# A change to a kernel

A Trainium2 kernel in raw Bass. Each change is traced through the code before it is run; then its result is given, and at the end why.

## The inputs

From the reference program:

~~~python
kernel_name = 'mk_hybrid_d1_jaxref_r8_c68f3c'
~~~

The reference program's inputs, by name, type and shape:

~~~text
L0_attn_a_x: float32 [4, 512, 128]
L0_attn_a_norm_w: float32 [2, 128]
L0_attn_a_in_proj_w: float32 [2, 512, 128]
L0_attn_a_conv_w: float32 [2, 256, 4]
L0_attn_a_conv_b: float32 [2, 256]
L0_attn_a_x_proj_w: float32 [2, 40, 256]
L0_attn_a_dt_w: float32 [2, 256, 8]
L0_attn_a_dt_b: float32 [2, 256]
L0_attn_a_A_log: float32 [2, 256, 16]
L0_attn_a_Dp: float32 [2, 256]
L0_attn_a_out_w: float32 [2, 128, 256]
L0_attn_b_Wq: float32 [128, 64]
L0_attn_b_Wk: float32 [128, 64]
L0_attn_b_Wg1: float32 [128, 16]
L0_attn_b_Wg2: float32 [16, 64]
L0_attn_b_Wv: float32 [128, 128]
L0_attn_b_Wg: float32 [128, 128]
L0_attn_b_bg: float32 [128]
L0_attn_b_Wo: float32 [128, 128]
L0_ffn_gate_w: float32 [8, 128]
L0_ffn_w1: float32 [8, 128, 512]
L0_ffn_b1: float32 [8, 512]
L0_ffn_w2: float32 [8, 512, 128]
L0_ffn_b2: float32 [8, 128]
~~~

## The kernel

This version passes the check below. Parts that the changes do not touch are left out, as marked.

~~~python
from contextlib import ExitStack
import numpy as np
import concourse.bass as bass
from concourse import mybir
P = 128
D = 128
B, SEQ = 4, 512
TOK = B * SEQ
NCH = 4
CH = TOK // NCH
LAYERS = 2
HALVES = 2
NST = 16
DTR = 8
KCONV = 4
BETA = 0.6
QTOK = 1024
SPAN = 64
UNITS = TOK // SPAN
UPB = SEQ // SPAN
GRP = 4
EXP, DFF, CAP = 8, 512, 320
SLOTS = EXP * CAP
NBLK = TOK // P
ST = SLOTS // P
GS = 4
NT = 3
FJ = DFF // P
HEADS, DK, DV = 16, 4, 8
GT = HEADS * DK * DV // P
EPS = 1e-5
FAR = 4096.0
# ... lines 33 to 35 left out
ALU = mybir.AluOpType
ACT = mybir.ActivationFunctionType
AX = mybir.AxisListType
SM = {}
_at = 0
for _name, _n in (("conv_w", LAYERS * HALVES * KCONV), ("conv_b", LAYERS * HALVES), ("dt_b", LAYERS * HALVES),
                  ("dp", LAYERS * HALVES), ("norm_w", LAYERS), ("a_log", LAYERS * HALVES * NST),
                  ("b1", EXP * FJ), ("bg", 1), ("gate", EXP)):
    SM[_name] = _at
    _at += _n
SMALL = _at
C_ID, C_AVG, C_AVG8, C_TRI, C_ONE, C_RAMP, C_EBASE, C_MASK, C_IOTA, C_CENTRE = range(10)
NCONST = 10
XW = 3 * 2 * NST + DTR
GQ, GK, GV, GG, GO, GG1, GEND = 0, 512, 1024, 1536, 1664, 1792, 1808
NORMS = [(True, None), (False, 0), (False, 1), (True, None), (True, None)]
def pieces(e):
    a = e * CAP
    out = []
    while a < (e + 1) * CAP:
        n = min(P - a % P, (e + 1) * CAP - a)
        out.append((a // P, a % P, n, a - e * CAP))
        a += n
    return out
def centred_before(k):
    return sum(c for c, _ in NORMS[:k])
def build(nc, io):
    with ExitStack() as ctx:
        def sb(name, shape, dt=F32):
            return ctx.enter_context(nc.sbuf_tensor(name, shape, dt))
        sems = {}
        def sem(name):
            if name not in sems:
                sems[name] = ctx.enter_context(nc.semaphore(name))
            return sems[name]
        X = sb("X", [P, TOK])
        F = sb("F", [P, 8 * TOK])
        BIG = sb("BIG", [P, 12 * TOK])
        STK = sb("STK", [P, TOK], BF16)
        SEL = sb("SEL", [P, NST, P], BF16)
        AUX = sb("AUX", [P, TOK])
        WIN = sb("WIN", [P, LAYERS, 4 * P])
        XPW = sb("XPW", [P, LAYERS, HALVES, XW])
        DTW = sb("DTW", [P, LAYERS, HALVES * P])
        WOUT = sb("WOUT", [P, LAYERS, HALVES, P])
        SMT = sb("SMT", [P, SMALL])
        CST = sb("CST", [P, NCONST, P])
        NEGA = sb("NEGA", [P, LAYERS * HALVES, NST])
        RTS = sb("RTS", [P, 9, NBLK])
        IDX = sb("IDX", [P, ST], U32)
        A0 = sb("A0", [P, HALVES * NST * (UNITS + 1)])
        PS = ctx.enter_context(nc.psum_tensor("PS", [P, 8, CH], F32))
# ... lines 88 to 91 left out
        RT = AUX[:, 0:10 * P].rearrange("p (i d) -> p i d", d=P)
        def tile(k):
            return BIG[:, (4 + k) * TOK:(5 + k) * TOK]
        XN = tile(7)
        def small(name, k=0):
            return SMT[:, SM[name] + k:SM[name] + k + 1]
        def ch(ap, c):
            return ap[:, c * CH:(c + 1) * CH]
        def flat(ap):
            return ap.rearrange("p a b -> p (a b)")
# ... lines 102 to 105 left out
        Y = u
        def slot(par, k):
            return BIG[:, (9 * par + k) * 1024:(9 * par + k + 1) * 1024].rearrange("p (m t) -> p m t", m=HALVES)
        def xpad(par):
            return BIG[:, (9 * par + 7) * 1024:(9 * par + 7) * 1024 + HALVES * (SEQ + 3)].rearrange(
                "p (m t) -> p m t", m=HALVES)
        def split_rest(par):
            return slot(par, 6)[0:96, 0, :]
        def split_mid(par):
            return slot(par, 5)[0:96, 0, :].bitcast(BF16)[:, 0:CH]
        def b_rows(par):
            return slot(par, 5)[0:NST, 1, :]
        def rank(par):
            return slot(par, 6)[:, 1, :]
# ... lines 120 to 143 left out
        centred = tile(4)
        sq_moe = tile(5)
        B2R = STK[:, :].bitcast(F32).rearrange("p (e d) -> p e d", e=EXP)
        GC = F[:, 8192:8192 + 2 * GT * P + HEADS * DK]
        GW = F[:, 9472:9472 + GEND]
        RED = GC[:, 0:GT * P].rearrange("p (g m) -> p g m", g=GT)
        SPR = GC[:, GT * P:2 * GT * P].rearrange("p (g m) -> p g m", g=GT)
        WG2 = GC[:, 2 * GT * P:2 * GT * P + HEADS * DK]
        token_dram = [nc.dram_tensor(f"tokens{k}", (TOK, D), F32, kind="Internal").ap() for k in (0, 1)]
        result_dram = [nc.dram_tensor(f"results{k}", (TOK, D), F32, kind="Internal").ap() for k in (0, 1)]
        def norm_input(k, c):
            if k == 0:
                return [(sem("x_loaded"), 16)]
            if k == 1:
                return [(sem("norm_out"), c + 1)]
            if k == 2:
                return [(sem("outproj_added"), c + 1)]
            if k == 3:
                return [(sem("moe_added"), c + 1)]
            return [(sem("o_copied"), c // 2 + 1)]
        def norm_buffers(k):
            src = tile(6) if k == 4 else X[:, :]
            dst = X[:, :] if k == 0 else (tile(6) if k == 4 else XN[:, :])
            t = {1: 4, 2: 0}.get(k, 3)
            return src, dst, tile(t), tile(t + 1), tile(t + 2)
        def norm_pe(pe, k):
            src, _, _, sq, _ = norm_buffers(k)
            avg = CST[:, C_AVG8, :] if k == 4 else avg_all
            if NORMS[k][0]:
                for c in range(NCH):
                    for s, v in norm_input(k, c):
                        pe.wait_ge(s, v)
                    pe.matmul(PS[:, c, :], avg, ch(src, c), start=True, stop=True).then_inc(sem("mean_ps"), 1)
            for c in range(NCH):
                pe.wait_ge(sem("squared"), NCH * k + c + 1)
                pe.matmul(PS[:, 4 + c, :], avg, ch(sq, c), start=True, stop=True).then_inc(sem("var_ps"), 1)
        def norm_act(act, k):
            src, _, xc, sq, rs = norm_buffers(k)
            for c in range(NCH):
                if NORMS[k][0]:
                    act.wait_ge(sem("centred"), NCH * centred_before(k) + c + 1)
                    a = xc
                else:
                    for s, v in norm_input(k, c):
                        act.wait_ge(s, v)
                    a = src
                nc.scalar.activation(ch(sq, c), ch(a, c), ACT.Square).then_inc(sem("squared"), 1)
            for c in range(NCH):
                act.wait_ge(sem("var_ps"), NCH * k + c + 1)
                nc.scalar.activation(ch(rs, c), PS[:, 4 + c, :], ACT.Ln, bias=eps_col).then_inc(sem("log_var"), 1)
            for c in range(NCH):
                act.wait_ge(sem("log_var"), NCH * k + c + 1)
                nc.scalar.activation(ch(rs, c), ch(rs, c), ACT.Exp, scale=-0.5).then_inc(sem("rstd"), 1)
        def norm_dve(dve, k):
            src, dst, xc, _, rs = norm_buffers(k)
            centre, w = NORMS[k]
            if centre:
                for c in range(NCH):
                    dve.wait_ge(sem("mean_ps"), NCH * centred_before(k) + c + 1)
                    nc.vector.tensor_tensor(ch(xc, c), ch(src, c), PS[:, c, :], ALU.subtract).then_inc(sem("centred"), 1)
            for c in range(NCH):
                dve.wait_ge(sem("rstd"), NCH * k + c + 1)
                if centre:
                    dve.wait_ge(sem("centred"), NCH * centred_before(k) + c + 1)
                    nc.vector.tensor_tensor(ch(dst, c), ch(xc, c), ch(rs, c), ALU.mult).then_inc(sem("norm_out"), 1)
                else:
                    nc.vector.scalar_tensor_tensor(out=ch(dst, c), in0=ch(src, c), scalar=small("norm_w", w),
                                                   in1=ch(rs, c), op0=ALU.mult, op1=ALU.mult).then_inc(sem("norm_out"), 1)
        def rows_until(k, h):
            return NT * EXP * k + sum(1 for e in range(EXP) for tl, _, _, _ in pieces(e) if tl <= h)
        def norm_done(k, c=NCH - 1):
            return NCH * k + c + 1
        eps_tile = sb("EPSC", [P, 2])
        eps_col = eps_tile[:, 0:1]
        block = ctx.enter_context(nc.Block())
        @block.sync
        def _(sp):
            sp.dma_start(CST[:, :, :], io["consts"]).then_inc(sem("consts_loaded"), 16)
            sp.dma_start(X[:, :], io["x"]).then_inc(sem("x_loaded"), 16)
            sp.dma_start(SMT[:, :], io["small"]).then_inc(sem("small_loaded"), 16)
            sp.dma_start(WIN[:, :, :], io["w_in"]).then_inc(sem("mamba_loaded"), 16)
            sp.dma_start(XPW[:, :, :, :], io["w_x"]).then_inc(sem("mamba_loaded"), 16)
            sp.dma_start(DTW[96:96 + DTR + 1, :, :], io["w_dt"]).then_inc(sem("mamba_loaded"), 16)
            sp.dma_start(WOUT[:, :, :, :], io["w_out"]).then_inc(sem("mamba_loaded"), 16)
            sp.dma_start(F[0:96, 0:NST * P], io["sel"]).then_inc(sem("sel_loaded"), 16)
            sp.wait_ge(sem("zeros"), 1)
            for k in (0, 1):
                sp.dma_start(result_dram[k].rearrange("(p r) d -> p (r d)", p=P),
                             F[:, 6144:6144 + TOK]).then_inc(sem("results_zeroed"), 16)
            for L in range(LAYERS):
                sp.wait_ge(sem("z_ps"), HALVES * NCH * (L + 1))
                for k in (0, 1):
                    sp.dma_start(rbm[k][SPAN:P, :], io["momentum"]).then_inc(sem("momentum_rows"), 16)
            sp.wait_ge(sem("gated"), LAYERS * UNITS)
            sp.wait_ge(sem("state1"), LAYERS * UNITS)
            sp.dma_start(XN[:, :], io["x"]).then_inc(sem("x_again"), 16)
            sp.dma_start(W1[:, :, :], io["w1"]).then_inc(sem("experts_loaded"), 16)
            sp.dma_start(W2[:, :, :, :], io["w2"]).then_inc(sem("experts_loaded"), 16)
            sp.dma_start(flat(B2R), io["b2"]).then_inc(sem("b2_loaded"), 16)
            for k in (0, 1):
                for c in range(NCH):
                    sp.wait_ge(sem("token_rows"), NBLK * k + 4 * (c + 1))
                    sp.dma_start(token_dram[k][c * CH:(c + 1) * CH, :].rearrange("(j p) d -> p j d", p=P),
                                 xtok[:, 4 * c:4 * c + 4, :]).then_inc(sem("tokens_stored"), 16)
                sp.wait_ge(sem("scattered"), 16 * ST * (k + 1))
                for c in range(NCH):
                    sp.dma_start(fetched[:, 4 * c:4 * c + 4, :],
                                 result_dram[k][c * CH:(c + 1) * CH, :].rearrange("(j p) d -> p j d", p=P)
                                 ).then_inc(sem(f"fetched{c}"), 16)
                if k == 0:
                    sp.dma_start(GW, io["w_gla"]).then_inc(sem("gla_loaded"), 16)
                    sp.dma_start(GC, io["gla_consts"]).then_inc(sem("gla_loaded"), 16)
            for c in range(NCH):
                sp.wait_ge(sem("moe_added"), NCH + c + 1)
                sp.dma_start(io["out"][:, c * CH:(c + 1) * CH], ch(X[:, :], c)).then_inc(sem("out_stored"), 16)
            sp.wait_ge(sem("tokens_stored"), 16 * NCH * 2)
            sp.wait_ge(sem("results_zeroed"), 32)
            sp.wait_ge(sem("scattered"), 16 * ST * 2)
            sp.wait_ge(sem("out_stored"), 16 * NCH)
# ... lines 263 to 270 left out
                    pool.wait_ge(sem("norm_out"), norm_done(0))
# ... lines 272 to 283 left out
                def split(c):
                    q = NCH * L + c
                    pool.wait_ge(sem("split_rest"), q + 1)
                    rest, mid = split_rest(c % 2), split_mid(c % 2)
                    part = slice(c * CH, (c + 1) * CH)
                    nc.gpsimd.tensor_copy(mid, rest).then_inc(sem("split_mid"), 1)
                    pool.wait_ge(sem("split_mid"), q + 1)
                    nc.gpsimd.tensor_copy(STK[32:64, part], mid[32:64, :]).then_inc(sem("split_done"), 1)
                    pool.wait_ge(sem("split_done"), 2 * q + 1)
                    nc.gpsimd.tensor_tensor(STK[64:96, part], rest[64:96, :], mid[64:96, :], ALU.subtract).then_inc(sem("split_done"), 1)
                    pool.wait_ge(sem("split_done"), 2 * q + 2)
                def sp_rest(c):
                    part = slice(c * CH, (c + 1) * CH)
                    pool.wait_ge(sem("sp_low"), NCH * L + c + 1)
                    pool.wait_ge(sem("sp_max"), NCH * L + c + 1)
                    nc.gpsimd.tensor_tensor(above[:, :, part], above[:, :, part], delta[:, :, part], ALU.subtract).then_inc(sem("sp_rest"), 1)
# ... lines 300 to 306 left out
                def inputs_of(s, base):
                    if not (isinstance(base, int) and base + s < 2):
                        pool.wait_ge(sem("ut_ps"), U0 + base + s - 1)
                    at = (base + s) * SPAN
                    sl = slice(at, at + SPAN) if isinstance(at, int) else bass.ds(at, SPAN)
                    nc.gpsimd.tensor_tensor(us[s % 2], delta[:, :, sl], xs[:, :, sl], ALU.mult).then_inc(sem("us_ready"), 1)
                def rows_of_b(s, base):
                    if not (isinstance(base, int) and base + s < 2):
                        pool.wait_ge(sem("v1_ps"), U0 + base + s - 1)
                        pool.wait_ge(sem("ut_ps"), U0 + base + s)
                    row = bt[:, base + s, :] if isinstance(base, int) else bt[:, bass.ds(base + s, 1), :].rearrange("p a n -> p (a n)")
                    nc.gpsimd.tensor_tensor(rbm[s % 2][0:SPAN, :].rearrange("p (n t) -> p n t", n=NST),
                                            CST[0:SPAN, C_MASK, 0:SPAN].unsqueeze(1).to_broadcast([SPAN, NST, SPAN]),
                                            row.unsqueeze(2).to_broadcast([SPAN, NST, SPAN]),
                                            ALU.mult).then_inc(sem("rb_ready"), 1)
                def fold(s, base):
                    p = prod[s % 2]
                    pool.wait_ge(sem("readout"), U0 + base + s + 1)
                    for h in (8, 4):
                        nc.gpsimd.tensor_tensor(p[:, :, 0:h, :], p[:, :, 0:h, :], p[:, :, h:2 * h, :], ALU.add
                                                ).then_inc(sem("folded"), 1)
                        if h == 8:
                            pool.wait_ge(sem("folded"), 2 * (U0 + base + s) + 1)
                def pool_slot(s, base, more=True):
                    if more:
                        inputs_of(s + 2, base)
                        rows_of_b(s + 2, base)
                    if not (isinstance(base, int) and base + s == 0):
                        fold(s - 1, base)
# ... lines 336 to 372 left out
        def _(act):
            chain = [0]
            def link(ins):
                chain[0] += 1
                ins.then_inc(sem("act_chain"), 1)
                act.wait_ge(sem("act_chain"), chain[0])
# ... lines 379 to 383 left out
            for L in range(LAYERS):
# ... lines 385 to 389 left out
                def inner_out(c):
                    q = NCH * L + c
                    for m in range(HALVES):
                        act.wait_ge(sem("inner_ps"), HALVES * q + m + 1)
                        if c >= 2:
                            act.wait_ge(sem("conv_done"), q - 1)
                        nc.scalar.activation(xpad(c % 2)[:, m, KCONV - 1:], PS[:, m, :], ACT.Copy).then_inc(sem("xb_out"), 1)
                def gate_out(c):
                    for m in range(HALVES):
                        act.wait_ge(sem("z_ps"), HALVES * (NCH * L + c) + m + 1)
                        nc.scalar.activation(ch(zs[:, m, :], c), PS[:, HALVES + m, :], ACT.Silu).then_inc(sem("z_out"), 1)
                def conv_out(c):
                    act.wait_ge(sem("conv_done"), NCH * L + c + 1)
                    nc.scalar.activation(xs[:, :, c * CH:(c + 1) * CH], slot(c % 2, 0), ACT.Silu).then_inc(sem("xs_ready"), 1)
                def small_out(c):
                    q = NCH * L + c
                    act.wait_ge(sem("xproj_ps"), q + 1)
                    nc.scalar.activation(rank(c % 2)[96:96 + DTR, :], PS[96:96 + DTR, 4, :], ACT.Copy).then_inc(sem("rank_ready"), 1)
                    nc.scalar.activation(b_rows(c % 2), PS[0:NST, 4, :], ACT.Copy).then_inc(sem("b_rows"), 1)
                def bt_out(c):
                    q = NCH * L + c
                    act.wait_ge(sem("bt_ps"), q + 1)
                    nc.scalar.activation(flat(bt[:, UPB * c:UPB * (c + 1), :]), PS[0:SPAN, 5, 0:UPB * NST], ACT.Copy
                                         ).then_inc(sem("bt_ready"), 1)
                def sp_abs(c):
                    act.wait_ge(sem("dt_ps"), NCH * L + c + 1)
                    nc.scalar.activation(delta[:, :, c * CH:(c + 1) * CH], PS[:, 6:8, :], ACT.Abs).then_inc(sem("sp_abs"), 1)
                def sp_max(c):
                    nc.scalar.activation(above[:, :, c * CH:(c + 1) * CH], PS[:, 6:8, :], ACT.Relu).then_inc(sem("sp_max"), 1)
                def sp_exp(c):
                    part = slice(c * CH, (c + 1) * CH)
                    act.wait_ge(sem("sp_abs"), NCH * L + c + 1)
                    nc.scalar.activation(delta[:, :, part], delta[:, :, part], ACT.Exp, scale=-1.0).then_inc(sem("sp_e"), 1)
                def skip_out(c):
                    act.wait_ge(sem("xs_ready"), NCH * L + c + 1)
                    for m in range(HALVES):
                        nc.scalar.activation(Y[:, m, c * CH:(c + 1) * CH], xs[:, m, c * CH:(c + 1) * CH], ACT.Copy,
                                             scale=small("dp", HALVES * L + m)).then_inc(sem("dx_ready"), 1)
# ... lines 428 to 453 left out
                def decays(gpar, part, tok0):
                    for j in range(8):
                        m, n = divmod(8 * part + j, NST)
                        sl = slice(tok0, tok0 + GRP * SPAN) if isinstance(tok0, int) else bass.ds(tok0, GRP * SPAN)
                        ins = nc.scalar.activation(
                            dec[gpar][:, m, :, n, 1:SPAN],
                            delta[:, m, sl].rearrange("p (j t) -> p j t", j=GRP)[:, :, 1:SPAN],
                            ACT.Exp, scale=NEGA[:, HALVES * L + m, n:n + 1])
                    if part == GRP - 1:
                        ins.then_inc(sem("decays_ready"), 1)
                def act_slot(s, base, group=True, turned=True):
                    if turned:
                        act.wait_ge(sem("ut_ps"), U0 + base + s + 3)
                        act.wait_ge(sem("v1_ps"), U0 + base + s + 1)
                        nc.scalar.activation(ut[s % 2][0:SPAN + NST, :], PS[0:SPAN + NST, 6, 0:256], ACT.Copy).then_inc(sem("ut_out"), 1)
                    if group:
                        g = s // GRP + 1
                        if s % GRP == 0 and not (isinstance(base, int) and base + s < GRP):
                            act.wait_ge(sem("state1"), U0 + base + s)
                        decays(g % 2, s % GRP, base * SPAN + g * GRP * SPAN)
                act.wait_ge(sem("zero_set"), 2)
                for part in range(GRP):
# ... lines 476 to 481 left out
                    if part == 2:
                        act.wait_ge(sem("dec_zeroed"), 2 * L + 2)
                        act.wait_ge(sem("a0_arg"), L + 1)
                        nc.scalar.activation(a0[:, :, :, 0:UNITS], a0[:, :, :, 0:UNITS], ACT.Exp).then_inc(sem("a0_exp"), 1)
                act_slot(0, 0)
                act_slot(1, 0)
# ... lines 488 to 491 left out
                    act_slot(s, UNITS - UPB, s < GRP, s + 2 < UPB)
            def moe(k):
                for c in range(NCH):
                    act.wait_ge(sem("centred_ps"), NCH * k + c + 1)
                    nc.scalar.activation(ch(sq_moe, c), PS[:, c, :], ACT.Square).then_inc(sem("moe_squared"), 1)
                act.wait_ge(sem("token_var_ps"), k + 1)
                nc.scalar.activation(RTS[:, 8, :], PS[:, 1, 256:256 + NBLK], ACT.Sqrt, bias=eps_col).then_inc(sem("token_std"), 1)
                act.wait_ge(sem("token_rstd"), k + 1)
                for t in range(NBLK):
                    act.wait_ge(sem("rows_ps"), NCH * k + t // 4 + 1)
                    nc.scalar.activation(xtok[:, t, :], PS[:, 4 + t // 4, t % 4 * P:(t % 4 + 1) * P], ACT.Copy,
                                         scale=RTS[:, 8, t:t + 1]).then_inc(sem("token_rows"), 1)
                act.wait_ge(sem("shifted"), k + 1)
                nc.scalar.activation(RT[:, 1, :], RT[:, 0, :], ACT.Exp).then_inc(sem("route_exp"), 1)
                for e in range(EXP):
                    for j in range(FJ):
                        act.wait_ge(sem("hid_ps"), FJ * (EXP * k + e) + j + 1)
                        if e >= 2 and j == 0:
                            act.wait_ge(sem("rows_made"), NT * (EXP * k + e - 1))
                        nc.scalar.activation(hid[e % 2][:, j, :], PS[:, 2 + j, 0:CAP], ACT.Relu,
                                             bias=small("b1", FJ * e + j)).then_inc(sem("hidden"), 1)
            moe(0)
            norm_act(act, 3)
            act.wait_ge(sem("gla_loaded"), 32)
            act.wait_ge(sem("rank16_ps"), 2)
            nc.scalar.activation(tile(5)[0:16, 0:QTOK], flat(PS[0:16, 0:2, :]), ACT.Copy).then_inc(sem("rank16"), 1)
            act.wait_ge(sem("kg_ps"), NCH)
            gates = tile(0)[:, 0:QTOK]
            link(nc.scalar.activation(gates, flat(PS[:, 4:6, :]), ACT.Abs))
            link(nc.scalar.activation(gates, gates, ACT.Exp, scale=-1.0))
            nc.scalar.activation(tile(1)[:, 0:QTOK], gates, ACT.Ln, bias=1.0).then_inc(sem("kg_log"), 1)
            def copy_o(th):
                act.wait_ge(sem("o_part"), GT * (th + 1))
                nc.scalar.activation(tile(6)[:, th * QTOK:(th + 1) * QTOK], flat(PS[:, 6:8, :]), ACT.Copy
                                     ).then_inc(sem("o_copied"), 1)
            def copy_v(i):
                act.wait_ge(sem("v_ps"), i + 1)
                if i >= 2:
                    act.wait_ge(sem("kv_done"), i - 1)
                nc.scalar.activation(zs[:, 0, (i % 2) * QTOK:(i % 2 + 1) * QTOK], flat(PS[:, 2:4, :]), ACT.Copy
                                     ).then_inc(sem("v_out"), 1)
            copy_v(0)
            act.wait_ge(sem("log_gate"), 1)
            nc.scalar.activation(gates, tile(2)[:, 0:QTOK], ACT.Exp, scale=1.0 / 16).then_inc(sem("gla_decay"), 1)
            copy_v(1)
            for c in range(NCH):
                act.wait_ge(sem("gate_ps"), c + 1)
                nc.scalar.activation(ch(xs[:, 0, :], c), PS[:, 6 + c % 2, :], ACT.Silu, bias=small("bg")).then_inc(sem("gate_out"), 1)
            for i in range(2 * GT):
                if i >= 2:
# ... lines 542 to 548 left out
        def _(dve):
            chain = [0]
            def link(ins):
                chain[0] += 1
                ins.then_inc(sem("dve_chain"), 1)
                dve.wait_ge(sem("dve_chain"), chain[0])
# ... lines 555 to 558 left out
            for L in range(LAYERS):
                norm_dve(dve, 1 + L)
                def sp_low(c):
                    q = NCH * L + c
                    part = slice(c * CH, (c + 1) * CH)
                    dve.wait_ge(sem("sp_e"), q + 1)
                    nc.vector.tensor_scalar(one_e[:, :, part], delta[:, :, part], 1.0, None, ALU.add).then_inc(sem("sp_u"), 1)
                    dve.wait_ge(sem("sp_u"), q + 1)
                    nc.vector.scalar_tensor_tensor(out=delta[:, :, part], in0=one_e[:, :, part], scalar=-1.0, in1=delta[:, :, part],
                                                   op0=ALU.add, op1=ALU.subtract).then_inc(sem("sp_low"), 1)
# ... lines 569 to 627 left out
                def dve_slot(s, base, groups):
# ... lines 629 to 646 left out
                    nc.vector.tensor_tensor(prod[par].rearrange("p m n t -> p m (n t)"), state.rearrange("p m n t -> p m (n t)"),
                                            flat(PS[:, 4:6, :]).unsqueeze(1).to_broadcast([P, HALVES, NST * SPAN]),
                                            ALU.mult).then_inc(sem("readout"), 1)
                    if not (isinstance(base, int) and base + s < 2):
                        gate(s - 2, base)
                def gate(s, base):
                    dve.wait_ge(sem("y_ps"), U0 + base + s + 1)
                    at = (base + s) * SPAN
                    sl = slice(at, at + SPAN) if isinstance(at, int) else bass.ds(at, SPAN)
                    nc.vector.tensor_tensor(Y[:, :, sl], PS[:, 7, 0:2 * SPAN].rearrange("p (m t) -> p m t", m=HALVES), zs[:, :, sl],
                                            ALU.mult).then_inc(sem("gated"), 1)
                dve_slot(0, 0, 0)
                dve_slot(1, 0, 0)
# ... lines 660 to 664 left out
                def add_projected(c):
                    dve.wait_ge(sem("outproj_ps"), NCH * L + c + 1)
                    nc.vector.tensor_tensor(ch(X[:, :], c), ch(X[:, :], c), PS[:, c, :], ALU.add).then_inc(sem("outproj_added"), 1)
                add_projected(0)
                gate(UPB - 2, UNITS - UPB)
# ... lines 670 to 675 left out
            for c in range(NCH):
                nc.vector.tensor_tensor(ch(X[:, :], c), ch(X[:, :], c), ch(XN, c), ALU.add).then_inc(sem("stream_added"), 1)
            def by_block(ap):
                return ap.rearrange("p (b e) -> p b e", e=EXP)
            def over(ap):
                return ap.unsqueeze(2).to_broadcast([P, NBLK, EXP])
            def moe(k):
                for c in range(NCH):
                    dve.wait_ge(sem("moe_squared"), NCH * k + c + 1)
                    nc.vector.tensor_copy(ch(centred, c), PS[:, c, :]).then_inc(sem("moe_centred"), 1)
                R = [RT[:, i, :] for i in range(10)]
                S = [RTS[:, i, :] for i in range(8)]
                dve.wait_ge(sem("token_std"), k + 1)
                nc.vector.reciprocal(RTS[:, 8, :], RTS[:, 8, :]).then_inc(sem("token_rstd"), 1)
                dve.wait_ge(sem("token_rstd"), k + 1)
                dve.wait_ge(sem("logits_ps"), k + 1)
                lg = R[9]
                link(nc.vector.tensor_tensor(by_block(lg), by_block(PS[:, 0, 0:P]), over(RTS[:, 8, :]), ALU.mult))
                link(nc.vector.tensor_reduce(S[0], by_block(lg), AX.X, ALU.max))
                nc.vector.tensor_tensor(by_block(R[0]), by_block(lg), over(S[0]), ALU.subtract).then_inc(sem("shifted"), 1)
                dve.wait_ge(sem("shifted"), k + 1)
                link(nc.vector.scalar_tensor_tensor(out=R[2], in0=R[0], scalar=0.0, in1=CST[:, C_RAMP, :],
                                                    op0=ALU.is_equal, op1=ALU.mult))
                link(nc.vector.tensor_reduce(S[1], by_block(R[2]), AX.X, ALU.max))
                nc.vector.tensor_tensor(by_block(R[3]), by_block(R[2]), over(S[1]), ALU.is_equal).then_inc(sem("chosen"), 1)
                dve.wait_ge(sem("counts_ps"), k + 1)
                tot = by_block(PS[:, 2, 0:P]).rearrange("p b e -> p e b")
                link(nc.vector.tensor_copy(R[4].rearrange("p (e b) -> p e b", b=NBLK), tot))
                link(nc.vector.memset(R[5], 1.0))
                link(nc.vector.memset(R[5].rearrange("p (e b) -> p e b", b=NBLK)[:, :, 0:1], 0.0))
                link(nc.vector.tensor_tensor_scan(R[6], R[5], R[4], 0.0, ALU.mult, ALU.add))
                link(nc.vector.tensor_tensor(R[6], R[6], R[4], ALU.subtract))
# ... lines 708 to 717 left out
                link(nc.vector.tensor_scalar(S[1], S[6], 1.0 / P, None, ALU.mult))
                dve.wait_ge(sem("route_exp"), k + 1)
                link(nc.vector.tensor_reduce(S[7], by_block(R[1]), AX.X, ALU.add))
                link(nc.vector.tensor_tensor(passed, S[1].unsqueeze(2).to_broadcast([P, NBLK, ST + 1]),
# ... lines 722 to 732 left out
                link(nc.vector.scalar_tensor_tensor(out=R[6][:, 0:ST], in0=PS[:, 3, 0:ST], scalar=64.0, in1=R[6][:, 0:ST],
                                                    op0=ALU.mult, op1=ALU.add))
                nc.vector.tensor_scalar(IDX[:, :], R[6][:, 0:ST], FAR, None, ALU.add).then_inc(sem("indices_ready"), 1)
                link(nc.vector.reciprocal(S[3], S[7]))
                link(nc.vector.tensor_tensor(S[7], S[3], S[5], ALU.mult))
                for t in range(NBLK):
                    nc.vector.tensor_scalar(diag[:, t, :], ident, S[7][:, t:t + 1], None, ALU.mult).then_inc(sem("diagonals"), 1)
                def turned(g):
                    dve.wait_ge(sem("disp_ps"), ST // GS * k + g + 1)
                    nc.vector.tensor_copy(xdisp[:, g * CH:(g + 1) * CH], PS[:, g % 2, :]).then_inc(sem("dispatched"), 1)
                turned(0)
                turned(1)
# ... lines 745 to 751 left out
            def made(k, e):
                if k == 0 and e == 0:
                    dve.wait_ge(sem("b2_loaded"), 16)
                dve.wait_ge(sem("rows2_ps"), EXP * k + e + 1)
                for i, (h, a, n, _) in enumerate(pieces(e)):
                    nc.vector.tensor_tensor(rows_out[a:a + n, h, :], PS[a:a + n, 6 + e % 2, i * P:(i + 1) * P],
                                            B2R[a:a + n, e, :], ALU.add).then_inc(sem("rows_made"), 1)
            moe(0)
            norm_dve(dve, 3)
            dve.wait_ge(sem("rank16_ps"), NCH)
            nc.vector.tensor_copy(tile(5)[0:16, QTOK:TOK], flat(PS[0:16, 2:4, :])).then_inc(sem("rank16"), 1)
            dve.wait_ge(sem("kg_log"), 1)
            nc.vector.scalar_tensor_tensor(out=tile(2)[:, 0:QTOK], in0=flat(PS[:, 4:6, :]), scalar=0.0,
                                           in1=tile(1)[:, 0:QTOK], op0=ALU.min, op1=ALU.subtract).then_inc(sem("log_gate"), 1)
            dve.wait_ge(sem("gla_decay"), 1)
            nc.vector.memset(tile(0)[:, 0:QTOK:SEQ], 0.0).then_inc(sem("gla_decay0"), 1)
            for i in range(2 * GT):
                vt = zs[:, 0, (i % 2) * QTOK:(i % 2 + 1) * QTOK]
# ... lines 770 to 774 left out
                nc.vector.scalar_tensor_tensor(out=kv, in0=flat(PS[:, 0:2, :]), scalar=DK ** -0.5, in1=vt,
                                               op0=ALU.mult, op1=ALU.mult).then_inc(sem("kv_done"), 1)
                dve.wait_ge(sem("decay_ps"), i + 1)
                dve.wait_ge(sem("kv_done"), i + 1)
                nc.vector.tensor_tensor_scan(st, flat(PS[:, 4:6, :]), kv, 0.0, ALU.mult, ALU.add).then_inc(sem("gla_state"), 1)
                dve.wait_ge(sem("q_ps"), i + 1)
                dve.wait_ge(sem("gla_state"), i + 1)
                if i >= 2:
                    dve.wait_ge(sem("o_part"), i - 1)
                nc.vector.tensor_tensor(out, st, flat(PS[:, 0:2, :]), ALU.mult).then_inc(sem("qs_done"), 1)
            norm_dve(dve, 4)
            dve.wait_ge(sem("gate_out"), NCH)
            dve.wait_ge(sem("norm_out"), norm_done(4))
            for c in range(NCH):
                nc.vector.tensor_tensor(ch(xs[:, 1, :], c), ch(tile(6), c), ch(xs[:, 0, :], c), ALU.mult).then_inc(sem("o_gated"), 1)
            for c in range(NCH):
                dve.wait_ge(sem("attn_ps"), c + 1)
                nc.vector.tensor_tensor(ch(X[:, :], c), ch(X[:, :], c), PS[:, c, :], ALU.add).then_inc(sem("attn_added"), 1)
            moe(1)
        @block.tensor
        def _(pe):
            def mm(out, lhsT, rhs, start=True, stop=True):
                return nc.tensor.matmul(out, lhsT, rhs, start=start, stop=stop)
            pe.wait_ge(sem("consts_loaded"), 16)
            norm_pe(pe, 0)
            for L in range(LAYERS):
                norm_pe(pe, 1 + L)
                if L == 0:
                    pe.wait_ge(sem("mamba_loaded"), 64)
                def in_proj(c, part):
                    q = NCH * L + c
                    pe.wait_ge(sem("norm_out"), norm_done(1 + L, c))
                    for m in range(HALVES):
                        if c > 0:
                            pe.wait_ge(sem("z_out" if part else "xb_out"), HALVES * (q - 1) + m + 1)
                        k = HALVES * part + m
                        mm(PS[:, k, :], WIN[:, L, k * P:(k + 1) * P], ch(XN, c)).then_inc(sem("z_ps" if part else "inner_ps"), 1)
                def x_proj(c):
                    q = NCH * L + c
                    part = slice(c * CH, (c + 1) * CH)
                    pe.wait_ge(sem("xs_ready"), q + 1)
                    if c:
                        pe.wait_ge(sem("rank_ready"), q)
                        pe.wait_ge(sem("split_rest"), q)
                        pe.wait_ge(sem("bt_ready"), q)
                    for m in range(HALVES):
                        ins = mm(PS[0:XW, 4, :], XPW[:, L, m, :], xs[:, m, part], m == 0, m == HALVES - 1)
                    ins.then_inc(sem("xproj_ps"), 1)
# ... lines 823 to 866 left out
                def sum_y(s, base):
                    pe.wait_ge(sem("folded"), 2 * (U0 + base + s) + 2)
                    if not (isinstance(base, int) and base + s == 0):
                        pe.wait_ge(sem("gated"), U0 + base + s)
                    at = (base + s) * SPAN
                    sl = slice(at, at + SPAN) if isinstance(at, int) else bass.ds(at, SPAN)
                    mm(PS[:, 7, 0:2 * SPAN], ident, Y[:, :, sl], True, False)
                    for n in range(4):
                        ins = mm(PS[:, 7, 0:2 * SPAN], ident, prod[s % 2][:, :, n, :], False, n == 3)
                    ins.then_inc(sem("y_ps"), 1)
                def out_proj(c):
                    pe.wait_ge(sem("gated"), U0 + UPB * (c + 1))
                    for m in range(HALVES):
                        ins = mm(PS[:, c, :], WOUT[:, L, m, :], Y[:, m, c * CH:(c + 1) * CH], m == 0, m == HALVES - 1)
                    ins.then_inc(sem("outproj_ps"), 1)
# ... lines 882 to 925 left out
            def moe(k):
                for c in range(NCH):
                    pe.wait_ge(sem("stream_added" if k == 0 else "attn_added"), c + 1)
                    mm(PS[:, c, :], CST[:, C_CENTRE, :], ch(X[:, :], c)).then_inc(sem("centred_ps"), 1)
                pe.wait_ge(sem("moe_centred"), NCH * (k + 1))
                for t in range(NBLK):
                    ins = mm(PS[:, 1, 256 + t:257 + t], sq_moe[:, t * P:(t + 1) * P], CST[:, C_AVG, 0:1])
                ins.then_inc(sem("token_var_ps"), 1)
                for t in range(NBLK):
                    ins = mm(PS[:, 0, EXP * t:EXP * (t + 1)], centred[:, t * P:(t + 1) * P],
                             SMT[:, SM["gate"]:SM["gate"] + EXP])
                ins.then_inc(sem("logits_ps"), 1)
                for c in range(NCH):
                    for t in range(4):
                        ins = nc.tensor.transpose(PS[:, 4 + c, t * P:(t + 1) * P],
                                                  centred[:, (4 * c + t) * P:(4 * c + t + 1) * P], ident)
                    ins.then_inc(sem("rows_ps"), 1)
                pe.wait_ge(sem("chosen"), k + 1)
                mm(PS[:, 1, 0:P], CST[:, C_TRI, :], RT[:, 3, :])
                mm(PS[:, 2, 0:P], CST[:, C_ONE, :], RT[:, 3, :]).then_inc(sem("counts_ps"), 1)
                for t in range(NBLK):
                    pe.wait_ge(sem("row_hot"), NBLK * k + t + 1)
                    ins = mm(PS[:, 3, 0:2 * ST], row_hot[:, t, :], tile_hot[:, t].rearrange("p i h -> p (i h)"),
                             t == 0, t == NBLK - 1)
                ins.then_inc(sem("index_ps"), 1)
                pe.wait_ge(sem("indices_ready"), k + 1)
                pe.wait_ge(sem("token_rows"), NBLK * (k + 1))
                if k == 0:
                    pe.wait_ge(sem("experts_loaded"), 32)
                def turn_rows(g):
                    pe.wait_ge(sem(f"gathered{g}"), 16 * GS * (k + 1))
                    if g >= 2:
                        pe.wait_ge(sem("dispatched"), ST // GS * k + g - 1)
                    for i in range(GS):
                        ins = nc.tensor.transpose(PS[:, g % 2, i * P:(i + 1) * P], rows_in[:, GS * g + i, :], ident)
                    ins.then_inc(sem("disp_ps"), 1)
                def first_layer(e):
                    pe.wait_ge(sem("dispatched"), ST // GS * k + ((e + 1) * CAP + CH - 1) // CH)
                    for j in range(FJ):
                        if e:
                            pe.wait_ge(sem("hidden"), FJ * (EXP * k + e - 1) + j + 1)
                        mm(PS[:, 2 + j, 0:CAP], W1[:, e, j * P:(j + 1) * P], xdisp[:, e * CAP:(e + 1) * CAP]
                           ).then_inc(sem("hid_ps"), 1)
                def second_layer(e):
                    pe.wait_ge(sem("hidden"), FJ * (EXP * k + e + 1))
                    if e >= 2:
                        pe.wait_ge(sem("rows_made"), NT * (EXP * k + e - 1))
                    for i, (_, a, n, s0) in enumerate(pieces(e)):
                        for j in range(FJ):
                            ins = mm(PS[a:a + n, 6 + e % 2, i * P:(i + 1) * P], hid[e % 2][:, j, s0:s0 + n], W2[:, e, j, :],
                                     j == 0, j == FJ - 1)
                    ins.then_inc(sem("rows2_ps"), 1)
# ... lines 978 to 996 left out
                pe.wait_ge(sem("norm_out"), norm_done(3, c))
                mm(PS[0:16, c, :], GW[:, GG1:GG1 + 16], ch(XN[:, :], c)).then_inc(sem("rank16_ps"), 1)
            pe.wait_ge(sem("norm_out"), norm_done(3))
            def gate(c):
                mm(PS[:, 6 + c % 2, :], GW[:, GG:GG + P], ch(XN[:, :], c)).then_inc(sem("gate_ps"), 1)
# ... lines 1002 to 1007 left out
            def part(i, bank, w0):
                th, g = divmod(i, GT)
                for j in range(2):
                    a = th * QTOK + j * CH
                    ins = mm(PS[:, bank + j, :], GW[:, w0 + g * P:w0 + (g + 1) * P], XN[:, a:a + CH])
                return ins
            def values(i):
                if i:
                    pe.wait_ge(sem("v_out"), i)
                part(i, 2, GV).then_inc(sem("v_ps"), 1)
            def keys(i):
                if i:
                    pe.wait_ge(sem("qs_done"), i)
                part(i, 0, GK).then_inc(sem("k_ps"), 1)
            def decay(i):
                th, g = divmod(i, GT)
                if i:
                    pe.wait_ge(sem("gla_state"), i)
                for j in range(2):
                    ins = mm(PS[:, 4 + j, :], SPR[th * kr:(th + 1) * kr, g, :],
                             tile(0)[th * kr:(th + 1) * kr, j * CH:(j + 1) * CH])
                ins.then_inc(sem("decay_ps"), 1)
            def read_out(i):
                th, g = divmod(i, GT)
                pe.wait_ge(sem("qs_done"), i + 1)
                if i == GT:
                    pe.wait_ge(sem("o_copied"), 1)
                for j in range(2):
                    ins = nc.tensor.matmul(PS[:, 6 + j, :], RED[:, g, :],
                                           tile(2)[:, (i % 2) * QTOK + j * CH:(i % 2) * QTOK + (j + 1) * CH],
                                           start=g == 0, stop=g == GT - 1)
                ins.then_inc(sem("o_part"), 1)
# ... lines 1040 to 1058 left out
            for c in range(NCH):
                pe.wait_ge(sem("o_gated"), c + 1)
                mm(PS[:, c, :], GW[:, GO:GO + P], ch(xs[:, 1, :], c)).then_inc(sem("attn_ps"), 1)
            moe(1)
_SHAPES = {
# ... lines 1064 to 1068 left out
def _constants():
# ... lines 1070 to 1077 left out
    lag = i[None, :SPAN] - i[:SPAN, None]
    c[:SPAN, C_MASK, :SPAN] = np.where(lag >= 0, BETA ** np.maximum(lag, 0).astype(np.float64), 0.0)
    momentum = np.eye(NST)[:, :, None] * BETA ** (1.0 + np.arange(SPAN))
    c[:, C_EBASE] = (i % EXP) * CAP - 1
    c[:, C_IOTA] = i[None]
    c[:, C_CENTRE] = np.eye(P) - 1.0 / D
    number = P * np.arange(NBLK)[None] + i[:, None] - FAR
    c[:, C_MASK, 64:64 + 2 * NBLK] = np.stack([number // 64, number % 64], 2).reshape(P, -1)
    k, r = np.arange(96), np.arange(NST)
    sel = np.repeat((k[:, None] % 32 == NST + r[None]).astype(np.float32)[:, :, None], P, 2).reshape(96, -1)
    g, row = np.arange(GT), np.arange(P)
    head = g[:, None] * (P // (DK * DV)) + row[None] // (DK * DV)
    dk, dv = row // DV % DK, row % DV
# ... lines 1091 to 1095 left out
def kernel(**inputs):
# ... lines 1097 to 1102 left out
    consts, sel, momentum, red, spr = _constants()
    def halves(v):
        v = v.reshape(LAYERS, HALVES, P, -1)
        return v.transpose(2, 0, 1, 3).reshape(P, -1)
# ... lines 1107 to 1134 left out
    io, host = {}, {}
    for name, shape in _SHAPES.items():
        host[f"in_{name}"] = np.ascontiguousarray(arrays[name])
        assert host[f"in_{name}"].shape == shape, (name, host[f"in_{name}"].shape, shape)
        io[name] = nc.dram_tensor(f"in_{name}", shape, F32, kind="ExternalInput").ap()
    io["out"] = nc.dram_tensor("out_x", (P, TOK), F32, kind="ExternalOutput").ap()
# ... lines 1141 to 1144 left out
~~~

## The check

Each version is built for the chip and then run in the instruction-level simulator with its race detector on. The run must end, and the outputs must be finite and agree with the reference within bounds. A version can fail by a data race, a semaphore race, a deadlock, NaN or inf, wrong values, a read of memory that it has not written, or a refusal by the build. The simulator fills memory that was never written with NaN and refuses most reads of bytes that still belong to an earlier tile.

## Change 1, to the kernel above

~~~diff
--- before.py
+++ after.py
@@ -44,8 +44,8 @@
     SM[_name] = _at
     _at += _n
 SMALL = _at
-C_ID, C_AVG, C_AVG8, C_TRI, C_ONE, C_RAMP, C_EBASE, C_MASK, C_IOTA, C_CENTRE = range(10)
-NCONST = 10
+C_ID, C_AVG, C_AVG8, C_TRI, C_ONE, C_RAMP, C_EBASE, C_MASK, C_IOTA, C_CENTRE, C_CENTRE8 = range(11)
+NCONST = 11
 XW = 3 * 2 * NST + DTR
 GQ, GK, GV, GG, GO, GG1, GEND = 0, 512, 1024, 1536, 1664, 1792, 1808
 NORMS = [(True, None), (False, 0), (False, 1), (True, None), (True, None)]
@@ -153,7 +153,7 @@
         result_dram = [nc.dram_tensor(f"results{k}", (TOK, D), F32, kind="Internal").ap() for k in (0, 1)]
         def norm_input(k, c):
             if k == 0:
-                return [(sem("x_loaded"), 16)]
+                return [(sem(f"x_loaded{c}"), 16)]
             if k == 1:
                 return [(sem("norm_out"), c + 1)]
             if k == 2:
@@ -165,29 +165,32 @@
             src = tile(6) if k == 4 else X[:, :]
             dst = X[:, :] if k == 0 else (tile(6) if k == 4 else XN[:, :])
             t = {1: 4, 2: 0}.get(k, 3)
-            return src, dst, tile(t), tile(t + 1), tile(t + 2)
+            return src, dst, tile(t + 1), tile(t + 2)
         def norm_pe(pe, k):
-            src, _, _, sq, _ = norm_buffers(k)
+            src, _, sq, _ = norm_buffers(k)
             avg = CST[:, C_AVG8, :] if k == 4 else avg_all
+            centring = CST[:, C_CENTRE8 if k == 4 else C_CENTRE, :]
             if NORMS[k][0]:
                 for c in range(NCH):
                     for s, v in norm_input(k, c):
                         pe.wait_ge(s, v)
-                    pe.matmul(PS[:, c, :], avg, ch(src, c), start=True, stop=True).then_inc(sem("mean_ps"), 1)
+                    pe.matmul(PS[:, c, :], centring, ch(src, c), start=True, stop=True).then_inc(sem("centred"), 1)
+            if k == 0:
+                pe.wait_ge(sem("consts_loaded"), 32)
             for c in range(NCH):
                 pe.wait_ge(sem("squared"), NCH * k + c + 1)
                 pe.matmul(PS[:, 4 + c, :], avg, ch(sq, c), start=True, stop=True).then_inc(sem("var_ps"), 1)
         def norm_act(act, k):
-            src, _, xc, sq, rs = norm_buffers(k)
+            src, _, sq, rs = norm_buffers(k)
             for c in range(NCH):
                 if NORMS[k][0]:
                     act.wait_ge(sem("centred"), NCH * centred_before(k) + c + 1)
-                    a = xc
+                    a = PS[:, c, :]
                 else:
                     for s, v in norm_input(k, c):
                         act.wait_ge(s, v)
-                    a = src
-                nc.scalar.activation(ch(sq, c), ch(a, c), ACT.Square).then_inc(sem("squared"), 1)
+                    a = ch(src, c)
+                nc.scalar.activation(ch(sq, c), a, ACT.Square).then_inc(sem("squared"), 1)
             for c in range(NCH):
                 act.wait_ge(sem("var_ps"), NCH * k + c + 1)
                 nc.scalar.activation(ch(rs, c), PS[:, 4 + c, :], ACT.Ln, bias=eps_col).then_inc(sem("log_var"), 1)
@@ -195,17 +198,12 @@
                 act.wait_ge(sem("log_var"), NCH * k + c + 1)
                 nc.scalar.activation(ch(rs, c), ch(rs, c), ACT.Exp, scale=-0.5).then_inc(sem("rstd"), 1)
         def norm_dve(dve, k):
-            src, dst, xc, _, rs = norm_buffers(k)
+            src, dst, _, rs = norm_buffers(k)
             centre, w = NORMS[k]
-            if centre:
-                for c in range(NCH):
-                    dve.wait_ge(sem("mean_ps"), NCH * centred_before(k) + c + 1)
-                    nc.vector.tensor_tensor(ch(xc, c), ch(src, c), PS[:, c, :], ALU.subtract).then_inc(sem("centred"), 1)
             for c in range(NCH):
                 dve.wait_ge(sem("rstd"), NCH * k + c + 1)
                 if centre:
-                    dve.wait_ge(sem("centred"), NCH * centred_before(k) + c + 1)
-                    nc.vector.tensor_tensor(ch(dst, c), ch(xc, c), ch(rs, c), ALU.mult).then_inc(sem("norm_out"), 1)
+                    nc.vector.tensor_tensor(ch(dst, c), PS[:, c, :], ch(rs, c), ALU.mult).then_inc(sem("norm_out"), 1)
                 else:
                     nc.vector.scalar_tensor_tensor(out=ch(dst, c), in0=ch(src, c), scalar=small("norm_w", w),
                                                    in1=ch(rs, c), op0=ALU.mult, op1=ALU.mult).then_inc(sem("norm_out"), 1)
@@ -218,8 +216,11 @@
         block = ctx.enter_context(nc.Block())
         @block.sync
         def _(sp):
-            sp.dma_start(CST[:, :, :], io["consts"]).then_inc(sem("consts_loaded"), 16)
-            sp.dma_start(X[:, :], io["x"]).then_inc(sem("x_loaded"), 16)
+            sp.dma_start(CST[:, C_CENTRE, :], io["consts"][:, C_CENTRE, :]).then_inc(sem("centring_loaded"), 16)
+            for c in range(NCH):
+                sp.dma_start(ch(X[:, :], c), io["x"][:, c * CH:(c + 1) * CH]).then_inc(sem(f"x_loaded{c}"), 16)
+            sp.dma_start(CST[:, 0:C_CENTRE, :], io["consts"][:, 0:C_CENTRE, :]).then_inc(sem("consts_loaded"), 16)
+            sp.dma_start(CST[:, C_CENTRE8, :], io["consts"][:, C_CENTRE8, :]).then_inc(sem("consts_loaded"), 16)
             sp.dma_start(SMT[:, :], io["small"]).then_inc(sem("small_loaded"), 16)
             sp.dma_start(WIN[:, :, :], io["w_in"]).then_inc(sem("mamba_loaded"), 16)
             sp.dma_start(XPW[:, :, :, :], io["w_x"]).then_inc(sem("mamba_loaded"), 16)
@@ -495,14 +496,14 @@
                     act.wait_ge(sem("centred_ps"), NCH * k + c + 1)
                     nc.scalar.activation(ch(sq_moe, c), PS[:, c, :], ACT.Square).then_inc(sem("moe_squared"), 1)
                 act.wait_ge(sem("token_var_ps"), k + 1)
-                nc.scalar.activation(RTS[:, 8, :], PS[:, 1, 256:256 + NBLK], ACT.Sqrt, bias=eps_col).then_inc(sem("token_std"), 1)
+                nc.scalar.activation(RTS[:, 8, :], PS[:, 3, 256:256 + NBLK], ACT.Sqrt, bias=eps_col).then_inc(sem("token_std"), 1)
                 act.wait_ge(sem("token_rstd"), k + 1)
                 for t in range(NBLK):
                     act.wait_ge(sem("rows_ps"), NCH * k + t // 4 + 1)
                     nc.scalar.activation(xtok[:, t, :], PS[:, 4 + t // 4, t % 4 * P:(t % 4 + 1) * P], ACT.Copy,
                                          scale=RTS[:, 8, t:t + 1]).then_inc(sem("token_rows"), 1)
                 act.wait_ge(sem("shifted"), k + 1)
-                nc.scalar.activation(RT[:, 1, :], RT[:, 0, :], ACT.Exp).then_inc(sem("route_exp"), 1)
+                nc.scalar.activation(RT[:, 1, :], RT[:, 1, :], ACT.Exp).then_inc(sem("route_exp"), 1)
                 for e in range(EXP):
                     for j in range(FJ):
                         act.wait_ge(sem("hid_ps"), FJ * (EXP * k + e) + j + 1)
@@ -685,19 +686,18 @@
                     nc.vector.tensor_copy(ch(centred, c), PS[:, c, :]).then_inc(sem("moe_centred"), 1)
                 R = [RT[:, i, :] for i in range(10)]
                 S = [RTS[:, i, :] for i in range(8)]
-                dve.wait_ge(sem("token_std"), k + 1)
-                nc.vector.reciprocal(RTS[:, 8, :], RTS[:, 8, :]).then_inc(sem("token_rstd"), 1)
-                dve.wait_ge(sem("token_rstd"), k + 1)
                 dve.wait_ge(sem("logits_ps"), k + 1)
-                lg = R[9]
-                link(nc.vector.tensor_tensor(by_block(lg), by_block(PS[:, 0, 0:P]), over(RTS[:, 8, :]), ALU.mult))
+                lg = PS[:, 0, 0:P]
                 link(nc.vector.tensor_reduce(S[0], by_block(lg), AX.X, ALU.max))
-                nc.vector.tensor_tensor(by_block(R[0]), by_block(lg), over(S[0]), ALU.subtract).then_inc(sem("shifted"), 1)
-                dve.wait_ge(sem("shifted"), k + 1)
+                link(nc.vector.tensor_tensor(by_block(R[0]), by_block(lg), over(S[0]), ALU.subtract))
                 link(nc.vector.scalar_tensor_tensor(out=R[2], in0=R[0], scalar=0.0, in1=CST[:, C_RAMP, :],
                                                     op0=ALU.is_equal, op1=ALU.mult))
                 link(nc.vector.tensor_reduce(S[1], by_block(R[2]), AX.X, ALU.max))
                 nc.vector.tensor_tensor(by_block(R[3]), by_block(R[2]), over(S[1]), ALU.is_equal).then_inc(sem("chosen"), 1)
+                dve.wait_ge(sem("token_std"), k + 1)
+                nc.vector.reciprocal(RTS[:, 8, :], RTS[:, 8, :]).then_inc(sem("token_rstd"), 1)
+                dve.wait_ge(sem("token_rstd"), k + 1)
+                nc.vector.tensor_tensor(by_block(R[1]), by_block(R[0]), over(RTS[:, 8, :]), ALU.mult).then_inc(sem("shifted"), 1)
                 dve.wait_ge(sem("counts_ps"), k + 1)
                 tot = by_block(PS[:, 2, 0:P]).rearrange("p b e -> p e b")
                 link(nc.vector.tensor_copy(R[4].rearrange("p (e b) -> p e b", b=NBLK), tot))
@@ -795,7 +795,7 @@
         def _(pe):
             def mm(out, lhsT, rhs, start=True, stop=True):
                 return nc.tensor.matmul(out, lhsT, rhs, start=start, stop=stop)
-            pe.wait_ge(sem("consts_loaded"), 16)
+            pe.wait_ge(sem("centring_loaded"), 16)
             norm_pe(pe, 0)
             for L in range(LAYERS):
                 norm_pe(pe, 1 + L)
@@ -929,12 +929,12 @@
                     mm(PS[:, c, :], CST[:, C_CENTRE, :], ch(X[:, :], c)).then_inc(sem("centred_ps"), 1)
                 pe.wait_ge(sem("moe_centred"), NCH * (k + 1))
                 for t in range(NBLK):
-                    ins = mm(PS[:, 1, 256 + t:257 + t], sq_moe[:, t * P:(t + 1) * P], CST[:, C_AVG, 0:1])
-                ins.then_inc(sem("token_var_ps"), 1)
-                for t in range(NBLK):
                     ins = mm(PS[:, 0, EXP * t:EXP * (t + 1)], centred[:, t * P:(t + 1) * P],
                              SMT[:, SM["gate"]:SM["gate"] + EXP])
                 ins.then_inc(sem("logits_ps"), 1)
+                for t in range(NBLK):
+                    ins = mm(PS[:, 3, 256 + t:257 + t], sq_moe[:, t * P:(t + 1) * P], CST[:, C_AVG, 0:1])
+                ins.then_inc(sem("token_var_ps"), 1)
                 for c in range(NCH):
                     for t in range(4):
                         ins = nc.tensor.transpose(PS[:, 4 + c, t * P:(t + 1) * P],
@@ -1081,6 +1081,7 @@
     c[:, C_EBASE] = (i % EXP) * CAP - 1
     c[:, C_IOTA] = i[None]
     c[:, C_CENTRE] = np.eye(P) - 1.0 / D
+    c[:, C_CENTRE8] = np.eye(P) - (i[:, None] // DV == i[None] // DV) / DV
     number = P * np.arange(NBLK)[None] + i[:, None] - FAR
     c[:, C_MASK, 64:64 + 2 * NBLK] = np.stack([number // 64, number % 64], 2).reshape(P, -1)
     k, r = np.arange(96), np.arange(NST)
~~~

### Trace

**1. The hunks.**
- Constants: `C_CENTRE8` is index 10 and `NCONST` is 11, so `CST` grows by 512 bytes per partition.
- `norm_input(0, c)` waits on `x_loaded{c}`.
- `norm_buffers` drops `xc`. `norm_pe` writes centred values to PSUM banks 0-3 and increments `centred`. `norm_act` squares from PSUM. `norm_dve` loses its subtraction and multiplies from PSUM.
- `sync`: the consts load becomes three DMAs (`centring_loaded`, `consts_loaded` twice), and X becomes four DMAs.
- `moe` on ACT and PE: the token variance moves from bank 1 to bank 3, columns 256-271, after the logits. The Exp runs in place on `RT[:, 1]`.
- `moe` on DVE: the max works on unscaled logits in bank 0. The reciprocal moves after `chosen`, and R[1] receives the scaled shift.
- `_constants`: row `C_CENTRE8` is filled.

**2. Space.** Bytes per partition: X 8192, F 65536, BIG 98304, STK 4096, SEL 4096, AUX 8192, WIN 4096, XPW 1664, DTW 2048, WOUT 2048, SMT 135*4 = 540, CST 11*512 = 5632, NEGA 256, RTS 576, IDX 80, A0 32*33*4 = 4224, EPSC 8. The sum is 209588. The Trainium skill gives about 208 KiB usable, which leaves about 3,200 bytes. Seventeen tensors padded by at most 31 bytes each still fit. Lines 88 to 91 are left out.

**3. The constant loads.** Columns 9, then 0..8, then 10 are loaded: disjoint and complete. PE starts after `centring_loaded` 16 and reads only row 9 until `pe.wait_ge(sem("consts_loaded"), 32)`. Two DMAs share that semaphore. The skill warns that an intermediate count says nothing about which bytes have landed, but 32 is the full total, so both have landed. Pool's use of `C_MASK` follows `norm_out` 4, which follows `var_ps`, which follows that wait. Could a left-out line still wait for `consts_loaded` 16 or for `x_loaded`? No printed line does.

**4. The new matrices.** `C_CENTRE8` is identity minus 1/8 inside groups of 8, symmetric, so its use as `lhsT` gives x minus the group mean. For k = 0 and 3, `C_CENTRE` gives x minus the mean over 128. The variance still multiplies the squares by `avg`. The values match the old subtraction up to fp32 rounding.

**5. X in four pieces.** Chunk c has its own semaphore, waited for at 16 before PE reads `ch(src, c)`. For k = 0 DVE overwrites X chunk c after `rstd` c+1. That follows the Ln, the variance matmul, the square, and the centring matmul that read X. Read before write is closed, and the in-place tile(6) of k = 4 has the same chain.

**6. PSUM collisions inside a norm.** PE writes bank c and increments on the matmul. ACT reads bank c after `centred`. DVE reads bank c after `rstd` c+1, and ACT's square of that chunk lies upstream of it. While DVE is on banks 0-3, ACT's part of the norm is on SBUF or on banks 4-7. Each DVE multiply has one PSUM and one SBUF input, which is legal.

**7. Who overwrites banks 0-3 while DVE still needs the centred values?** They now live until the multiply.
- After k = 0: norm 1 has no centring. `in_proj(0, 0)` waits for `norm_out` 5, and all four norm-0 multiplies precede that increment.
- After k = 3: rank16 writes bank c after `norm_done(3, c)`, the multiply of that same bank.
- After k = 4: `attn_ps` waits for `o_gated`, which DVE issues after `norm_done(4)`.

None of the three overtakes a reader.

**8. Waits lost with the DVE subtraction.** Formerly a square also implied that DVE had left its previous phase. Does anything rest on that?
- Norm 3: variance matmuls write banks 4-7. PE issues all four centring matmuls first, the last after `moe_added` 4, so moe(0) has left every chunk's bank. Squares go to tile(4), the old `centred` of moe. Its printed readers are PE matmuls issued earlier, and matmuls complete in program order.
- Norm 4: chunk 0 needs only `o_copied` 1. PE reaches norm 4 after `read_out(15)`, which waited for `qs_done` 16, so DVE's scan buffers and banks 0-5 are finished. Banks 6 and 7 are written only after the centring of c = 2, which waited for `o_copied` 2.
- Norm 0: `eps_col` is read by Ln, and its write is not shown. If its order rested only on the removed DVE increment, a race would appear. Lines 379 to 383 and 555 to 558 are left out, so this stays open.

**9. Moe, PE order.** All four `moe_centred` increments come first, and each follows `moe_squared`, so banks 0-3 are free of ACT and DVE. Logits fill bank 0 columns 0-127, then variance fills bank 3 columns 256-271. DVE reduces bank 0 while PE writes bank 3 and then banks 4-7: no shared bank. Each of these matmuls is a start-and-stop on its own columns, so clearing bits harms nothing.

**10. Why bank 3?** `chosen` no longer follows `token_std`, so the TRI matmul on bank 1 may run before ACT's Sqrt. With the variance still in bank 1 that would collide. It reads `PS[:, 3, 256:256 + NBLK]`, and banks 1 and 2 are not involved. Bank 3 is next written by the index matmuls after `row_hot`. Its maker is left out, but a slot row needs the counts, and DVE consumes `counts_ps` only after passing `token_std`. Sqrt's read has then completed.

**11. Can the new order wait in a circle?** For k = 0: PE signals logits, then variance, then rows. DVE needs `logits_ps` 1 only, reaches `chosen` 1, then waits for `token_std` 1, which ACT gives after `token_var_ps` 1. ACT then needs `token_rstd` 1, which DVE gives without further conditions. PE waits for `chosen` 1, then gives `counts_ps`. For k = 1 every number is 2 with one increment per pass. No cycle.

**12. Same-engine dependencies on DVE.** The skill says a DVE read-after-write needs a semaphore. S[0] and R[0] are linked, as are R[2] and S[1]. The reciprocal is followed by the wait on `token_rstd`. `shifted` is incremented by the write of R[1], which ACT awaits. DVE's next R[1] read is after `route_exp`. The removed wait on `shifted` is replaced by the link on R[0].

**13. Values.** Zero marks the maximum before scaling as after it, because the inverse deviation is positive. The Exp receives `R[0]` times `RTS[:, 8]`, as before. R[9] is simply unused in printed lines. ACT's in-place Exp on R[1] is elementwise.

**14. Weighing.** No certain fault appears. Small doubts are unseen waits on the split semaphores and the order of the epsilon write. The riskiest new access is DVE's late read of `PS[:, c, :]` in `norm_dve`. It is closed by `pe.wait_ge(sem("norm_out"), norm_done(3, c))` and its counterparts in `in_proj` and the attention output. The moved variance is closed by the choice of bank 3. The forecast is a pass.

Verdict before the run: it passes the check (chance of passing: 83 in 100).

### Result

The version passed the check.

## Why change 1 passed

A near version failed with a data race:

~~~text
PsumBankConflict: PSUM bank conflict (core 0): Activation READ(PS) and the earlier PE WRITE(PS) both use PSUM bank 1, partitions 0-31, and nothing orders them: the earlier instruction is PE instruction #2261 and engine Activation is only synchronized with PE instructions through #2244.
Prior Instruction I-5936 :  PE Matmult wait:S[chosen]>=1 out=[dt.float32@PS_set+512:[[4096, 128], [1, 128]]] in=[dt.float32@AUX_set+384:[[2048, 128], [1, 128]], dt.float32@CST_set+384:[[1408, 128], [1, 128]]] start_tensor_calc=True stop_tensor_calc=True tile_size=(128, 128) tile_position=(0, 0) 
[cut]
~~~

From that version to this one:

~~~diff
--- before.py
+++ after.py
@@ -497,5 +497,5 @@
                     nc.scalar.activation(ch(sq_moe, c), PS[:, c, :], ACT.Square).then_inc(sem("moe_squared"), 1)
                 act.wait_ge(sem("token_var_ps"), k + 1)
-                nc.scalar.activation(RTS[:, 8, :], PS[:, 1, 256:256 + NBLK], ACT.Sqrt, bias=eps_col).then_inc(sem("token_std"), 1)
+                nc.scalar.activation(RTS[:, 8, :], PS[:, 3, 256:256 + NBLK], ACT.Sqrt, bias=eps_col).then_inc(sem("token_std"), 1)
                 act.wait_ge(sem("token_rstd"), k + 1)
                 for t in range(NBLK):
@@ -934,5 +934,5 @@
                 ins.then_inc(sem("logits_ps"), 1)
                 for t in range(NBLK):
-                    ins = mm(PS[:, 1, 256 + t:257 + t], sq_moe[:, t * P:(t + 1) * P], CST[:, C_AVG, 0:1])
+                    ins = mm(PS[:, 3, 256 + t:257 + t], sq_moe[:, t * P:(t + 1) * P], CST[:, C_AVG, 0:1])
                 ins.then_inc(sem("token_var_ps"), 1)
                 for c in range(NCH):
~~~

The easiest break was the token variance in `moe`. Before the change, DVE waited for `token_std` ahead of the logits work, so `chosen` implied that ACT's Sqrt had finished. The change moves that wait below the increment of `chosen`, so PE's `mm(PS[:, 1, 0:P], CST[:, C_TRI, :], RT[:, 3, :])` can run before or during Sqrt.

The near version kept the variance at `PS[:, 1, 256:256 + NBLK]`. Its message names this pair: an Activation read and a PE Matmult with `wait:S[chosen]>=1`, output at `PS_set+512` (bank 1), operands from `AUX_set+384` (`RT[:, 3, :]`) and `CST_set+384` (`C_TRI`). Activation is synchronized with PE only through #2244; the matmul is #2261. The columns are disjoint, yet the bank is shared. The PSUM page states the rule: accesses by two engines to one bank and quadrant collide whatever the address.

The passing version reads `PS[:, 3, 256:256 + NBLK]`. The two matmuls released by `chosen` write banks 1 and 2. The next printed writer of bank 3 waits for `row_hot`. Its maker is not printed, so the likely order is that DVE makes the rows after its wait on `counts_ps`, which comes after its wait on `token_std`.

On a chip. No chip run of this version is shown, and a pass in the simulator leaves that open.

The trace in hindsight. Step 10 decided it and named the collision that the near version shows. It rests partly on a left-out line, the maker of `row_hot`.

Step 8 is false at "PE reaches norm 4 after `read_out(15)`, which waited for `qs_done` 16": `GT` is 512 / 128 = 4, so DVE's loop over `range(2 * GT)` ends at i = 7, and the last call is `read_out(7)`, which waits for `qs_done` 8. The calls that place it before norm 4 are left out. The printed `o_copied` waits put chunk 2 after `o_part` 8, but chunk 0 only after `o_part` 4.

The simulator's pass settles, for that run, the doubts of steps 3 and 8 about unseen waits and the write of the epsilon column. Step 2's sum, 209588, is right.

To carry over. When a wait moves below the increment that releases another engine, list the PSUM banks that engine then writes, and check that no read formerly covered by the wait shares a bank and quadrant with them, even at disjoint columns, unless something else still orders the pair.
